# Rework of the deferred Vector work (due by place, owned per stream) and of the step layout in the attention and feed-forward streams

A Trainium2 kernel in Tile, reviewed for correctness before it was run.

## The reference

~~~python
import numpy as np
import jax
import jax.numpy as jnp
def _softmax(x, axis=-1):
    return jax.nn.softmax(x, axis=axis)
def _gelu(x):
    return jax.nn.gelu(x, approximate=True)
def _silu(x):
    return jax.nn.silu(x)
def _sigmoid(x):
    return jax.nn.sigmoid(x)
def _layernorm(x, axis=-1, eps=1e-05):
    m = jnp.mean(x, axis=axis, keepdims=True)
    v = jnp.var(x, axis=axis, keepdims=True)
    return (x - m) / jnp.sqrt(v + eps)
def _scatter_add(tgt, idx, src, axis=0):
    return tgt.at[idx].add(src)
def _segment_sum(src, seg, n):
    return jax.ops.segment_sum(src, seg, n)
kernel_name = 'mk_perceiver_d1_seqx_r4_3a2d67'
def setup_inputs(seed: int=0):
    np.random.seed(seed)
    _w = jnp.asarray
    def _rec_inputs():
        import jax
        import jax.numpy as jnp
        _rk = jax.random.key(seed)
        x = -0.0002928 + 1 * jax.random.normal(jax.random.fold_in(_rk, 1), (64, 64, 256), jnp.float32)
        _lenS = 64 - jax.random.randint(jax.random.fold_in(_rk, 7), (64,), 0, max(1, 64 // 4) + 1, jnp.int32)
        _lenS2 = 256 - jax.random.randint(jax.random.fold_in(_rk, 8), (64,), 0, max(1, 256 // 4) + 1, jnp.int32)
        _ctx_1024P = jax.random.normal(jax.random.fold_in(_rk, 11), (64, 16, 256), jnp.float32)
        _ctx_1024c = jax.random.dirichlet(jax.random.fold_in(_rk, 511), 0.3 * jnp.ones((16,), jnp.float32), (64, 256))
        _ctx_1024t = jnp.einsum('bsk,bkd->bsd', _ctx_1024c, _ctx_1024P)
        _ctx_1024t = _ctx_1024t * jax.lax.rsqrt(jnp.mean(jnp.square(_ctx_1024t)) + 1e-12) * 0.953939
        ctx_1024 = -1.39393e-06 + 0.999914 * (_ctx_1024t + 0.3 * jax.random.normal(jax.random.fold_in(_rk, 611), (64, 256, 256), jnp.float32))
        return (x, ctx_1024)
    x, ctx_1024 = _rec_inputs()
    def _L0_xattn_setup():
        import jax, jax.numpy as jnp
        import numpy as np
        D_MODEL = 256
        N_HEADS = 16
        D_KEYS = D_MODEL // N_HEADS
        key = jax.random.key(seed)
        ks = jax.random.split(key, 11)
        B, L, S = (2, 512, 512)
        inp = {'queries': jax.random.normal(ks[0], (B, L, D_MODEL), dtype=jnp.float32), 'keys': jax.random.normal(ks[1], (B, S, D_MODEL), dtype=jnp.float32), 'values': jax.random.normal(ks[2], (B, S, D_MODEL), dtype=jnp.float32), 'Wq': jax.random.normal(ks[3], (D_MODEL, D_MODEL), dtype=jnp.float32) / np.sqrt(D_MODEL), 'bq': jax.random.normal(ks[4], (D_MODEL,), dtype=jnp.float32) / np.sqrt(D_MODEL), 'Wk': jax.random.normal(ks[5], (D_MODEL, D_MODEL), dtype=jnp.float32) / np.sqrt(D_MODEL), 'bk': jax.random.normal(ks[6], (D_MODEL,), dtype=jnp.float32) / np.sqrt(D_MODEL), 'Wv': jax.random.normal(ks[7], (D_MODEL, D_MODEL), dtype=jnp.float32) / np.sqrt(D_MODEL), 'bv': jax.random.normal(ks[8], (D_MODEL,), dtype=jnp.float32) / np.sqrt(D_MODEL), 'Wo': jax.random.normal(ks[9], (D_MODEL, D_MODEL), dtype=jnp.float32) / np.sqrt(D_MODEL), 'bo': jax.random.normal(ks[10], (D_MODEL,), dtype=jnp.float32) / np.sqrt(D_MODEL)}
        return inp
    _L0_xattn_all = _L0_xattn_setup()
    _L0_xattn_in = {k: v for k, v in _L0_xattn_all.items() if k in ('Wq', 'bq', 'Wk', 'bk', 'Wv', 'bv', 'Wo', 'bo')}
    del _L0_xattn_all
    def _L0_attn_setup():
        import jax, jax.numpy as jnp
        import numpy as np
        D_MODEL = 256
        N_HEADS = 16
        D_HEAD = D_MODEL // N_HEADS
        key = jax.random.key(seed)
        ks = jax.random.split(key, 5)
        s = 0.02
        return {'x': jax.random.normal(ks[0], (4, 512, D_MODEL), dtype=jnp.float32), 'w_qkv': jax.random.normal(ks[1], (D_MODEL, 3 * D_MODEL), dtype=jnp.float32) * s, 'b_qkv': jnp.zeros((3 * D_MODEL,), dtype=jnp.float32), 'w_out': jax.random.normal(ks[2], (D_MODEL, D_MODEL), dtype=jnp.float32) * s, 'b_out': jnp.zeros((D_MODEL,), dtype=jnp.float32)}
    _L0_attn_all = _L0_attn_setup()
    _L0_attn_in = {k: v for k, v in _L0_attn_all.items() if k in ('w_qkv', 'b_qkv', 'w_out', 'b_out')}
    del _L0_attn_all
    def _L0_ffn_setup():
        import jax, jax.numpy as jnp
        import numpy as np
        HIDDEN = 256
        INNER = 1024
        def _weight_quant(w):
            scale = 1.0 / jnp.clip(jnp.mean(jnp.abs(w)), 1e-05)
            wq = jnp.clip(jnp.round(w * scale), -1.0, 1.0) / scale
            return w + jax.lax.stop_gradient(wq - w)
        def _act_quant(x):
            scale = 127.0 / jnp.clip(jnp.max(jnp.abs(x), axis=-1, keepdims=True), 1e-05)
            xq = jnp.clip(jnp.round(x * scale), -128.0, 127.0) / scale
            return x + jax.lax.stop_gradient(xq - x)
        def _bitlinear(x, w):
            return jnp.einsum('bsi,oi->bso', _act_quant(x), _weight_quant(w))
        key = jax.random.key(seed)
        k0, k1, k2, k3 = jax.random.split(key, 4)
        x = jax.random.normal(k0, (4, 512, HIDDEN), dtype=jnp.float32)
        w_gate = jax.random.normal(k1, (INNER, HIDDEN), dtype=jnp.float32) / np.sqrt(HIDDEN)
        w_up = jax.random.normal(k2, (INNER, HIDDEN), dtype=jnp.float32) / np.sqrt(HIDDEN)
        w_down = jax.random.normal(k3, (HIDDEN, INNER), dtype=jnp.float32) / np.sqrt(INNER)
        return {'x': x, 'w_gate': w_gate, 'w_up': w_up, 'w_down': w_down}
    _L0_ffn_all = _L0_ffn_setup()
    _L0_ffn_in = {k: v for k, v in _L0_ffn_all.items() if k in ('w_gate', 'w_up', 'w_down')}
    del _L0_ffn_all
    return {'x': x, 'ctx_1024': ctx_1024, 'L0_xattn_Wq': _L0_xattn_in['Wq'], 'L0_xattn_bq': _L0_xattn_in['bq'], 'L0_xattn_Wk': _L0_xattn_in['Wk'], 'L0_xattn_bk': _L0_xattn_in['bk'], 'L0_xattn_Wv': _L0_xattn_in['Wv'], 'L0_xattn_bv': _L0_xattn_in['bv'], 'L0_xattn_Wo': _L0_xattn_in['Wo'], 'L0_xattn_bo': _L0_xattn_in['bo'], 'L0_attn_w_qkv': _L0_attn_in['w_qkv'], 'L0_attn_b_qkv': _L0_attn_in['b_qkv'], 'L0_attn_w_out': _L0_attn_in['w_out'], 'L0_attn_b_out': _L0_attn_in['b_out'], 'L0_ffn_w_gate': _L0_ffn_in['w_gate'], 'L0_ffn_w_up': _L0_ffn_in['w_up'], 'L0_ffn_w_down': _L0_ffn_in['w_down']}
def reference(x, ctx_1024, L0_xattn_Wq, L0_xattn_bq, L0_xattn_Wk, L0_xattn_bk, L0_xattn_Wv, L0_xattn_bv, L0_xattn_Wo, L0_xattn_bo, L0_attn_w_qkv, L0_attn_b_qkv, L0_attn_w_out, L0_attn_b_out, L0_ffn_w_gate, L0_ffn_w_up, L0_ffn_w_down):
    import jax
    import jax.numpy as jnp
    def _L0_xattn_ref(queries, keys, values, Wq, bq, Wk, bk, Wv, bv, Wo, bo):
        import jax, jax.numpy as jnp
        import numpy as np
        D_MODEL = 256
        N_HEADS = 16
        D_KEYS = D_MODEL // N_HEADS
        B, L, _ = queries.shape
        S = keys.shape[1]
        H, E = (N_HEADS, D_KEYS)
        scale = E ** (-0.5)
        q = (queries @ Wq.T + bq).reshape(B, L, H, E)
        k = (keys @ Wk.T + bk).reshape(B, S, H, E)
        v = (values @ Wv.T + bv).reshape(B, S, H, E)
        scores = jnp.einsum('blhe,bshe->bhls', q, k)
        attn = jax.nn.softmax(scores * scale, axis=-1)
        out = jnp.einsum('bhls,bshe->blhe', attn, v).reshape(B, L, H * E)
        return out @ Wo.T + bo
    def _L0_attn_ref(x, w_qkv, b_qkv, w_out, b_out):
        import jax, jax.numpy as jnp
        import numpy as np
        D_MODEL = 256
        N_HEADS = 16
        D_HEAD = D_MODEL // N_HEADS
        B, T, C = x.shape
        qkv = x @ w_qkv + b_qkv
        q, k, v = jnp.split(qkv, 3, axis=-1)
        def heads(t):
            return t.reshape(B, T, N_HEADS, D_HEAD).transpose(0, 2, 1, 3)
        q, k, v = (heads(q), heads(k), heads(v))
        att = jnp.einsum('bhqd,bhkd->bhqk', q, k) / jnp.sqrt(jnp.float32(D_HEAD))
        causal = jnp.tril(jnp.ones((T, T), dtype=bool))
        att = jnp.where(causal, att, -jnp.inf)
        att = jax.nn.softmax(att, axis=-1)
        y = jnp.einsum('bhqk,bhkd->bhqd', att, v)
        y = y.transpose(0, 2, 1, 3).reshape(B, T, C)
        return y @ w_out + b_out
    def _L0_ffn_ref(x, w_gate, w_up, w_down):
        import jax, jax.numpy as jnp
        import numpy as np
        HIDDEN = 256
        INNER = 1024
        def _weight_quant(w):
            scale = 1.0 / jnp.clip(jnp.mean(jnp.abs(w)), 1e-05)
            wq = jnp.clip(jnp.round(w * scale), -1.0, 1.0) / scale
            return w + jax.lax.stop_gradient(wq - w)
        def _act_quant(x):
            scale = 127.0 / jnp.clip(jnp.max(jnp.abs(x), axis=-1, keepdims=True), 1e-05)
            xq = jnp.clip(jnp.round(x * scale), -128.0, 127.0) / scale
            return x + jax.lax.stop_gradient(xq - x)
        def _bitlinear(x, w):
            return jnp.einsum('bsi,oi->bso', _act_quant(x), _weight_quant(w))
        gate = jax.nn.silu(_bitlinear(x, w_gate))
        up = _bitlinear(x, w_up)
        return _bitlinear(gate * up, w_down)
    x = x + _L0_xattn_ref(_layernorm(x, axis=-1), ctx_1024, ctx_1024, L0_xattn_Wq, L0_xattn_bq, L0_xattn_Wk, L0_xattn_bk, L0_xattn_Wv, L0_xattn_bv, L0_xattn_Wo, L0_xattn_bo)
    x = x + _L0_attn_ref(_layernorm(x, axis=-1), L0_attn_w_qkv, L0_attn_b_qkv, L0_attn_w_out, L0_attn_b_out)
    x = x + _L0_ffn_ref(_layernorm(x, axis=-1), L0_ffn_w_gate, L0_ffn_w_up, L0_ffn_w_down)
    return x
_drawn_inputs = setup_inputs
def setup_inputs(seed=0):
    import zlib
    import numpy as np
    out = dict(_drawn_inputs(seed))
    spreads = {'L0_attn_b_qkv': (0.0, 0.287), 'L0_attn_b_out': (0.0, 0.1)}
    factors = {'L0_xattn_bq': 4.361, 'L0_xattn_bk': 8.0}
    for name, (base, spread) in spreads.items():
        noise = np.random.default_rng([zlib.crc32(name.encode()), seed]).standard_normal(out[name].shape)
        drawn = base * np.exp(spread * noise) if base else spread * noise
        out[name] = jnp.asarray(drawn.astype(out[name].dtype))
    for name, factor in factors.items():
        out[name] = (out[name] * factor).astype(out[name].dtype)
    return out
~~~

## The kernel before

This version passed the check below.

~~~python
from contextlib import ExitStack
import concourse.bass as bass
import concourse.tile as tile
from concourse import mybir
from concourse._compat import with_exitstack
F32 = mybir.dt.float32
BF16 = mybir.dt.bfloat16
AF = mybir.ActivationFunctionType
ALU = mybir.AluOpType
AX = mybir.AxisListType
PSUM = bass.MemoryType.PSUM
P = 128
D = 256
H = 16
E = D // H
KC = D // P
NJ = P // (2 * E)
B = 64
T = 64
S = 256
SC = S // P
G = 8
NG = B // G
NT = G * T
NI = NT // P
FF = 1024
FC = FF // P
MAGIC = 12582912.0
NEG = -3.0e38
EPS = 1e-5
@with_exitstack
def tile_perceiver(ctx: ExitStack, tc: tile.TileContext, a: dict, out: bass.AP):
    nc = tc.nc
    order = ctx.enter_context(ExitStack())
    const = ctx.enter_context(tc.tile_pool(name="const", bufs=1))
    io = ctx.enter_context(tc.tile_pool(name="io", bufs=3))
    act = ctx.enter_context(tc.tile_pool(name="act", bufs=2))
    att = ctx.enter_context(tc.tile_pool(name="att", bufs=2))
    small = ctx.enter_context(tc.tile_pool(name="small", bufs=4))
    ps_sc = ctx.enter_context(tc.tile_pool(name="ps_sc", bufs=1, space=PSUM))
    ps_mm = ctx.enter_context(tc.tile_pool(name="ps_mm", bufs=4, space=PSUM))
    def mm_tile(name, dtype=F32):
        return ps_mm.tile([P, 512 if dtype == F32 else 1024], dtype, tag="mm", name=name)
    def constant(name, dtype=F32, eng=None):
        src = a[name]
        t = const.tile(list(src.shape), dtype, name=name)
        (eng or nc.scalar).dma_start(t, src)
        return t
    def load_x(g):
        t = io.tile([P, NI, D], F32, tag="x", name=f"x_{g}", bufs=4)
        nc.sync.dma_start(t, a["x"][g])
        return t
    def load_ctx(bp):
        t = io.tile([P, KC, 2 * S], F32, tag="cT", name=f"cT_{bp}", bufs=2)
        nc.sync.dma_start(t, a["ctx"][bp])
        return t
    cTs = {0: load_ctx(0)}
    wT = {n: constant("w" + n, eng=nc.sync) for n in "kv"}
    bkc = constant("bk_c")
    xs = {0: load_x(0)}
    ident = constant("ident")
    wT["q"] = constant("wq", eng=nc.sync)
    par = constant("par")
    qpar = constant("qpar")
    bqc, bqkc = constant("bq_c"), constant("bqk_c")
    bqc, bqkc = constant("bq_c"), constant("bqk_c")
    sel = constant("sel", BF16)
    cTs[1] = load_ctx(1)
    wT["o"] = constant("wo", eng=nc.sync)
    causal = constant("causal")
    bvc, bv2c = constant("bv_c"), constant("bv2_c")
    brow = att.tile([P, 2, D], F32, tag="PT", name="brow")
    for i, name in enumerate(("bo_r", "bo2_r")):
        nc.scalar.dma_start(brow[:, i, :], a[name])
    xs[1] = load_x(1)
    wqkv = constant("wqkv", eng=nc.sync)
    wout = constant("wout", eng=nc.sync)
    ident16 = const.tile([P, P], BF16, name="ident16")
    nc.vector.tensor_copy(ident16, ident)
    magic = const.tile([P, 1], F32, name="magic")
    nc.gpsimd.memset(magic, MAGIC)
    mhalf = const.tile([P, NI], F32, name="mhalf")
    nc.gpsimd.memset(mhalf, -0.5)
    ones = const.tile([P, P], F32, name="ones")
    nc.gpsimd.memset(ones, 1.0)
    def query_bias(col, name):
        t = const.tile([P, KC, 2], F32, name=name)
        for hg in range(KC):
            nc.vector.tensor_scalar(t[:, hg, :], qpar, col[:, hg:hg + 1], None, ALU.mult)
        return t
    bqm, bqm2 = query_bias(bqc, "bqm"), query_bias(bqkc, "bqm2")
    def out_bias(w, vcol, brow, name):
        rep = att.tile([P, KC, P], F32, tag="PS", name=f"rep_{name}")
        nc.vector.tensor_copy(rep, vcol.unsqueeze(2).to_broadcast([P, KC, P]))
        pm = mm_tile(f"ob_{name}")
        for kc in range(KC):
            nc.tensor.matmul(pm[:, 0:D], rep[:, kc, :], w[:, kc, :], start=(kc == 0),
                             stop=(kc == KC - 1))
        t = const.tile([P, D], F32, name=name)
        nc.vector.tensor_tensor(t, pm[:, 0:D], brow, ALU.add)
        return t
    msl = []
    for i in range(2):
        t = const.tile([P, NJ, 32], BF16, name=f"msl_{i}")
        nc.gpsimd.memset(t, 0.0)
        msl.append(t)
    def load_quantised(name, ni, no, eng):
        raw = att.tile([P, ni, no], F32, tag="PT", name=f"wffn_{name}")
        eng.dma_start(raw, a["w" + name])
        flat = raw.rearrange("p c d -> p (c d)")
        part = small.tile([P, 1], F32, tag="wpart", name=f"wpart_{name}")
        nc.vector.tensor_reduce(part, flat, AX.X, ALU.add, apply_absolute_value=True)
        total = mm_tile(f"wtotal_{name}")
        nc.tensor.matmul(total[:, 0:1], ones, part, start=True, stop=True)
        unit = const.tile([P, 1], F32, name=f"unit_{name}")
        nc.vector.tensor_scalar(unit, total[:, 0:1], 1.0 / (P * ni * no), EPS, ALU.mult, ALU.max)
        scale = small.tile([P, 1], F32, tag="wscale", name=f"wscale_{name}")
        nc.vector.reciprocal(scale, unit)
        nc.vector.tensor_scalar(flat, flat, scale, MAGIC, ALU.mult, ALU.add)
        nc.vector.tensor_scalar(flat, flat, MAGIC + 1.0, MAGIC - 1.0, ALU.min, ALU.max)
        t = const.tile([P, ni, no], BF16, name=f"wq_{name}")
        nc.gpsimd.tensor_scalar(t.rearrange("p c d -> p (c d)"), flat, MAGIC, None, ALU.subtract)
        return t, unit
    def ln_stats(src, name, mv, tiles):
        for i in tiles:
            st = small.tile([P, 6], F32, tag="st", name=f"st_{name}_{i}")
            nc.vector.bn_stats(st, src[:, i, :])
            nc.vector.bn_aggr(mv[:, i, :], st)
    def ln_rstd(mv, name):
        var = small.tile([P, NI], F32, tag="var", name=f"var_{name}")
        nc.gpsimd.tensor_scalar(var, mv[:, :, 1], EPS, None, ALU.add)
        y = small.tile([P, NI], F32, tag="rstd", name=f"rstd_{name}")
        nc.gpsimd.tensor_tensor(y, var, mhalf, ALU.pow)
        t = small.tile([P, NI], F32, tag="newton", name=f"newton_{name}")
        nc.gpsimd.tensor_tensor(t, y, y, ALU.mult)
        nc.gpsimd.tensor_tensor(t, t, var, ALU.mult)
        nc.gpsimd.tensor_scalar(t, t, -0.5, 1.5, ALU.mult, ALU.add)
        nc.gpsimd.tensor_tensor(y, y, t, ALU.mult)
        return y
    def ln_apply(src, mv, y, name):
        xn = act.tile([P, NI, D], F32, tag="xn", name=f"xn_{name}", bufs=2)
        for i in range(NI):
            nc.vector.tensor_scalar(xn[:, i, :], src[:, i, :], mv[:, i, 0:1], y[:, i:i + 1],
                                    ALU.subtract, ALU.mult)
        return xn
    def moments(name):
        return small.tile([P, NI, 2], F32, tag="mv", name=f"mv_{name}")
    def transposed(src, name, t, kc):
        pt = mm_tile(f"tp_{name}_{kc}")
        for i in range(NI):
            nc.tensor.transpose(pt[:, i * P:(i + 1) * P], src[:, i, kc * P:(kc + 1) * P], ident)
        nc.scalar.copy(t[:, kc, :], pt)
    def features(w, c0, src, name):
        pm = mm_tile(name)
        for kc in range(KC):
            nc.tensor.matmul(pm, w[:, kc, c0:c0 + P], src[:, kc, :], start=(kc == 0),
                             stop=(kc == KC - 1))
        return pm
    def queries(w, bias, xnT, name, qm, hg):
        pm = features(w, hg * P, xnT, f"q_{name}_{hg}")
        for h in range(2):
            nc.scalar.activation(qm[:, hg, :, h, :], pm.rearrange("p (b q) -> p b q", q=T),
                                 AF.Identity, bias=bias[:, hg, h:h + 1], scale=qpar[:, h:h + 1])
    def keys(w, c0, bias, src, name, kT, hg):
        pm = features(w, c0 + hg * P, src, f"k_{name}_{hg}")
        nc.scalar.activation(kT[:, hg, :], pm, AF.Identity, bias=bias)
    def values(w, c0, src, name, v, i0):
        pm = mm_tile(f"v_{name}_{i0}")
        for i in range(2):
            for kc in range(KC):
                nc.tensor.matmul(pm[:, i * D:(i + 1) * D],
                                 src[:, kc, (i0 + i) * P:(i0 + i + 1) * P],
                                 w[:, kc, c0:c0 + D], start=(kc == 0), stop=(kc == KC - 1))
        nc.scalar.copy(v[:, i0:i0 + 2, :], pm.rearrange("p (i d) -> p i d", d=D))
    def add_projected(w, yT, xg, name, i):
        pm = mm_tile(f"o_{name}_{i}")
        for kc in range(KC):
            nc.tensor.matmul(pm[:, 0:D], yT[:, kc, i * P:(i + 1) * P], w[:, kc, :], start=(kc == 0),
                             stop=(kc == KC - 1))
        later.append((0.5, lambda: nc.vector.tensor_tensor(xg[:, i, :], pm[:, 0:D], xg[:, i, :],
                                                           ALU.add)))
    def add_bias(xg, bias, i0):
        nc.gpsimd.tensor_tensor(xg[:, i0:i0 + 2, :], xg[:, i0:i0 + 2, :],
                                bias.unsqueeze(1).to_broadcast([P, 2, D]), ALU.add)
    def scores_max(n, qm, kT):
        sc = ps_sc.tile([P, NJ, 512], F32, tag="sc", name=f"sc_{n}")
        b, k0 = n % G, (n % 2) * S
        for hg in range(KC):
            for j in range(NJ):
                r = slice(2 * E * j, 2 * E * (j + 1))
                nc.tensor.matmul(sc[:, j, hg * S:(hg + 1) * S],
                                 qm[r, hg, b, :, :].rearrange("p h q -> p (h q)"),
                                 kT[r, hg, k0:k0 + S], start=True, stop=True)
        nm = small.tile([P, NJ, KC], F32, tag="nm", name=f"nm_{n}")
        nc.vector.tensor_reduce(nm, sc.rearrange("p j (c s) -> p j c s", s=S), AX.X, ALU.max,
                                negate=True)
        ms = msl[n % 2]
        nc.vector.tensor_copy(ms[:, :, 0:KC], nm)
        nc.vector.tensor_tensor(nm, nm, ms[:, :, 0:KC], ALU.subtract)
        nc.vector.tensor_copy(ms[:, :, KC:2 * KC], nm)
        nc.vector.tensor_tensor(ms[:, :, 2 * KC:3 * KC], nm, ms[:, :, KC:2 * KC], ALU.subtract)
        return ms
    def max_rows(n, ms):
        pt = mm_tile(f"mtp_{n}", BF16)
        nc.tensor.transpose(pt[:, 0:P], ms.rearrange("p j s -> p (j s)"), ident16)
        mT = small.tile([P, P], BF16, tag="mT", name=f"mT_{n}", bufs=2)
        nc.scalar.copy(mT, pt[:, 0:P])
        return mT
    def probabilities(n, qm, kT, mT):
        b, k0 = n % G, (n % 2) * S
        sc = ps_sc.tile([P, NJ, 512], F32, tag="sc", name=f"scT_{n}")
        for hg in range(KC):
            for j in range(NJ):
                r = slice(2 * E * j, 2 * E * (j + 1))
                nc.tensor.matmul(sc[:, j, hg * S:(hg + 1) * S], sel[r, hg, :],
                                 mT[r, :].unsqueeze(1).to_broadcast([2 * E, SC, P]),
                                 start=True, stop=False, skip_group_check=True)
            for c in range(SC):
                for j in range(NJ):
                    r = slice(2 * E * j, 2 * E * (j + 1))
                    o = hg * S + c * P
                    nc.tensor.matmul(sc[:, j, o:o + P], kT[r, hg, k0 + c * P:k0 + (c + 1) * P],
                                     qm[r, hg, b, :, :].rearrange("p h q -> p (h q)"),
                                     start=False, stop=True, skip_group_check=True)
        pT = att.tile([P, NJ, KC, SC, P], F32, tag="PT", name=f"PT_{n}")
        pS = att.tile([P, NJ, KC, P], F32, tag="PS", name=f"PS_{n}")
        for j in range(0, NJ, 2):
            nc.scalar.activation(pT[:, j:j + 2].rearrange("p j c k n -> p j (c k n)"), sc[:, j:j + 2, :],
                                 AF.Exp)
            nc.gpsimd.tensor_tensor(pS[:, j:j + 2], pT[:, j:j + 2, :, 0, :], pT[:, j:j + 2, :, 1, :],
                                    ALU.add)
        return pT, pS
    def cross_av(n, pT, pS, v, yT):
        av = mm_tile(f"av_{n}")
        for hg in range(KC):
            for c in range(SC):
                for j in range(NJ):
                    d0 = hg * P + 2 * E * j
                    nc.tensor.matmul(av[2 * E * j:2 * E * (j + 1), hg * P:(hg + 1) * P],
                                     v[:, (n % 2) * SC + c, d0:d0 + 2 * E], pT[:, j, hg, c, :],
                                     start=(c == 0), stop=(c == SC - 1))
        for hg in range(KC):
            for j in range(NJ):
                nc.tensor.matmul(av[2 * E * j:2 * E * (j + 1), D + hg * P:D + (hg + 1) * P],
                                 ones[:, 0:2 * E], pS[:, j, hg, :], start=True, stop=True)
        a4 = av.rearrange("p (c h q) -> p c h q", h=2, q=T)
        t = small.tile([P, 2 * KC, T], F32, tag="keep", name=f"keep_{n}", bufs=2)
        nc.scalar.activation(t, a4[:, :, 0, :], AF.Copy, scale=par[:, 0:1])
        later.append((1.4, lambda: cross_out(n, a4, t, yT)))
    def cross_out(n, a4, t, yT):
        nc.vector.scalar_tensor_tensor(t, a4[:, :, 1, :], par[:, 1:2], t, ALU.mult, ALU.add)
        nc.vector.reciprocal(t[:, KC:, :], t[:, KC:, :])
        b = n % G
        nc.vector.tensor_tensor(yT[:, :, b * T:(b + 1) * T], t[:, 0:KC, :], t[:, KC:, :], ALU.mult)
    def later_stats(src, name, mv, tiles):
        later.append((0.6 * len(tiles), lambda: ln_stats(src, name, mv, tiles)))
    def self_attention(g, xg, yTa):
        nm = f"s{g}"
        d, s, pTs = {}, {}, {}
        def add_cross(i):
            if not i:
                d["mv"] = moments(nm)
            add_projected(wT["o"], yTa, xg, f"a{g}", i)
            later_stats(xg, nm, d["mv"], (i,))
        def root():
            d["y"] = ln_rstd(d["mv"], nm)
        def norm():
            d["xn"] = ln_apply(xg, d["mv"], d["y"], nm)
        def turn(kc):
            if not kc:
                d["xnT"] = act.tile([P, KC, NT], F32, tag="xnT", name=f"xnT_{nm}")
            transposed(d["xn"], nm, d["xnT"], kc)
        def query(hg):
            if not hg:
                d["qm"] = act.tile([P, KC, G, 2, T], F32, tag="sqm", name=f"sqm_{g}", bufs=1)
            queries(wqkv, bqm2, d["xnT"], nm, d["qm"], hg)
        def key(hg):
            if not hg:
                d["kT"] = act.tile([P, KC, NT], F32, tag="skT", name=f"skT_{g}", bufs=1)
            keys(wqkv, D, bqkc[:, KC + hg:KC + hg + 1], d["xnT"], nm, d["kT"], hg)
        def value(i0):
            if not i0:
                d["v"] = act.tile([P, NI, D], F32, tag="sv", name=f"sv_{g}", bufs=1)
            values(wqkv, 2 * D, d["xnT"], nm, d["v"], i0)
        def scores(hg, j0):
            scs = [mm_tile(f"ssc_{g}_{hg}_{j0 + i}") for i in range(2)]
            for b in range(G):
                for h in range(2):
                    for i in range(2):
                        r = slice(2 * E * (j0 + i), 2 * E * (j0 + i + 1))
                        nc.tensor.matmul(scs[i][h * T:(h + 1) * T, b * T:(b + 1) * T],
                                         d["qm"][r, hg, b, h, :], d["kT"][r, hg, b * T:(b + 1) * T],
                                         start=True, stop=True)
            for i in range(2):
                later.append((1.4, lambda i=i: masked(hg, j0 + i, scs[i])))
        def masked(hg, j, sc):
            k = f"{nm}_{hg}_{j}"
            t = s[hg, j] = att.tile([P, G, T], F32, tag="s", name=f"s_{k}", bufs=4)
            nc.vector.tensor_tensor(t, sc.rearrange("p (b k) -> p b k", k=T),
                                    causal.unsqueeze(1).to_broadcast([P, G, T]), ALU.add)
            mx = small.tile([P, G], F32, tag="smax", name=f"smax_{k}")
            nc.vector.tensor_reduce(mx, t, AX.X, ALU.max)
            nc.gpsimd.tensor_tensor(t, t, mx.unsqueeze(2).to_broadcast([P, G, T]), ALU.subtract)
        def exps(hg, j0):
            for j in (j0, j0 + 1):
                nc.scalar.activation(s[hg, j], s[hg, j], AF.Exp)
        def normalise(hg, j0):
            for j in (j0, j0 + 1):
                later.append((0.85, lambda j=j: divided(hg, j)))
        def divided(hg, j):
            t = s[hg, j]
            tot = small.tile([P, G], F32, tag="stot", name=f"stot_{nm}_{hg}_{j}")
            nc.vector.reduce_sum(tot, t, axis=AX.X)
            nc.vector.reciprocal(tot, tot)
            nc.gpsimd.tensor_tensor(t, t, tot.unsqueeze(2).to_broadcast([P, G, T]), ALU.mult)
        def transpose(hg, j0):
            for j in (j0, j0 + 1):
                t = s.pop((hg, j))
                pt = mm_tile(f"stp_{g}_{hg}_{j}")
                for bp in range(G // 2):
                    nc.tensor.transpose(pt[:, bp * P:(bp + 1) * P],
                                        t[:, 2 * bp:2 * bp + 2, :].rearrange("p b k -> p (b k)"),
                                        ident)
                pT = pTs[hg, j] = att.tile([P, G // 2, P], F32, tag="spT", name=f"spT_{g}_{hg}_{j}",
                                           bufs=4)
                nc.scalar.copy(pT.rearrange("p b n -> p (b n)"), pt)
        def product(hg):
            if not hg:
                d["yT"] = act.tile([P, KC, NT], F32, tag="yT", name=f"yT_{nm}", bufs=3)
            av = [mm_tile(f"sav_{g}_{hg}_{bl}") for bl in range(2)]
            for bp in range(G // 2):
                for bl in range(2):
                    r = slice(bl * T, (bl + 1) * T)
                    for j in range(NJ):
                        d0 = hg * P + 2 * E * j
                        nc.tensor.matmul(av[bl][2 * E * j:2 * E * (j + 1), bp * P:(bp + 1) * P],
                                         d["v"][r, bp, d0:d0 + 2 * E], pTs[hg, j][r, bp, :], start=True,
                                         stop=True)
            for bl in range(2):
                a4 = av[bl].rearrange("p (bp h q) -> p bp h q", h=2, q=T)
                t = small.tile([P, G // 2, T], F32, tag="skeep", name=f"skeep_{g}_{hg}_{bl}", bufs=2)
                nc.scalar.activation(t, a4[:, :, 0, :], AF.Copy, scale=par[:, 0:1])
                later.append((0.5, lambda bl=bl, a4=a4, t=t: keep(hg, bl, a4, t)))
        def keep(hg, bl, a4, t):
            y4 = d["yT"][:, hg, :].rearrange("p (bp bl q) -> p bp bl q", bl=2, q=T)
            nc.vector.scalar_tensor_tensor(y4[:, :, bl, :], a4[:, :, 1, :], par[:, 1:2], t, ALU.mult,
                                           ALU.add)
        def add_self(i):
            if not i:
                mvs[g] = moments(f"f{g}")
            add_projected(wout, d["yT"], xg, nm, i)
            later_stats(xg, f"f{g}", mvs[g], (i,))
        def step(pe, lag, *calls):
            return pe, lag, lambda: [f(*k) for f, *k in calls]
        return [
            *(step(True, 1, (add_cross, i)) for i in range(NI)), step(False, 1, (root,)),
            step(False, 2, (norm,)), step(True, 1, (turn, 0)), step(True, 1, (turn, 1)),
            step(True, 1, (query, 0)),
            step(True, 1, (key, 0)), step(True, 1, (query, 1)), step(True, 1, (key, 1)),
            step(True, 1, (scores, 0, 0)), step(True, 1, (value, 0)), step(True, 1, (scores, 0, 2)),
            step(True, 1, (value, 2), (exps, 0, 0)), step(False, 1, (normalise, 0, 0), (exps, 0, 2)),
            step(True, 2, (transpose, 0, 0), (normalise, 0, 2)), step(True, 1, (scores, 1, 0)),
            step(True, 1, (transpose, 0, 2)), step(True, 1, (scores, 1, 2)),
            step(True, 1, (product, 0), (exps, 1, 0)), step(False, 1, (normalise, 1, 0), (exps, 1, 2)),
            step(True, 2, (transpose, 1, 0), (normalise, 1, 2)), step(False, 1, (add_bias, xg, bo2_r, 0)),
            step(True, 1, (transpose, 1, 2)), step(True, 1, (product, 1), (add_bias, xg, bo2_r, 2)),
            *(step(True, 1, (add_self, i)) for i in range(NI))]
    def row_scale(src, name):
        k = src.shape[1]
        amax = small.tile([P, k], F32, tag=f"amax{k}", name=f"amax_{name}")
        nc.vector.tensor_reduce(amax, src, AX.X, ALU.max, apply_absolute_value=True)
        nc.vector.tensor_scalar(amax, amax, EPS, None, ALU.max)
        scale = small.tile([P, k], F32, tag=f"qscale{k}", name=f"qscale_{name}")
        nc.vector.reciprocal(scale, amax)
        nc.vector.tensor_scalar(scale, scale, 127.0, None, ALU.mult)
        unit = small.tile([P, k], F32, tag=f"qunit{k}", name=f"qunit_{name}")
        nc.vector.tensor_scalar(unit, amax, 1.0 / 127.0, None, ALU.mult)
        return scale, unit
    def ffn(g, xg):
        nm = f"f{g}"
        d, h, hqs, units, scs = {}, {}, {}, {}, {}
        def root():
            d["mv"] = mvs.pop(g)
            d["y"] = ln_rstd(d["mv"], nm)
        def norm():
            d["xn"] = ln_apply(xg, d["mv"], d["y"], nm)
        def row_scales():
            later.append((2.3, scale_rows))
        def scale_rows():
            scale, unit = row_scale(d["xn"], f"x{g}")
            u = d["u"] = small.tile([P, 2, NI], F32, tag="units", name=f"units_{g}", bufs=2)
            nc.vector.tensor_scalar(u[:, 0, :], unit, g_unit, None, ALU.mult)
            nc.vector.tensor_scalar(u[:, 1, :], unit, u_unit, None, ALU.mult)
            for i in range(NI):
                nc.vector.tensor_scalar(d["xn"][:, i, :], d["xn"][:, i, :], scale[:, i:i + 1], MAGIC,
                                        ALU.mult, ALU.add)
        def round_rows():
            d["q"] = act.tile([P, NI, D], BF16, tag="q", name=f"q_{nm}", bufs=1)
            nc.vector.tensor_scalar(d["q"], d["xn"], MAGIC, 127.0, ALU.subtract, ALU.min)
        def turn_rows():
            pt = mm_tile(f"qtp_{nm}", BF16)
            for i in range(NI):
                for kc in range(KC):
                    o = (i * KC + kc) * P
                    nc.tensor.transpose(pt[:, o:o + P], d["q"][:, i, kc * P:(kc + 1) * P], ident16)
            qT = d["qT"] = act.tile([P, NI, KC, P], BF16, tag="qT", name=f"qT_{nm}", bufs=1)
            nc.scalar.copy(qT.rearrange("p i k n -> p (i k n)"), pt)
        def gate_up(i, n0):
            gate, up = mm_tile(f"gate_{nm}_{i}_{n0}"), mm_tile(f"up_{nm}_{i}_{n0}")
            for w, pm in ((wg, gate), (wu, up)):
                for kc in range(KC):
                    nc.tensor.matmul(pm, d["qT"][:, i, kc, :], w[:, kc, n0:n0 + 512],
                                     start=(kc == 0), stop=(kc == KC - 1))
            if not n0:
                h[i] = act.tile([P, 1, FF], F32, tag="h", name=f"h_{nm}_{i}")
            sl = act.tile([P, 512], F32, tag="silu", name=f"silu_{nm}_{i}_{n0}")
            nc.scalar.activation(sl, gate, AF.Silu, scale=d["u"][:, 0, i:i + 1])
            later.append((0.75, lambda: nc.vector.scalar_tensor_tensor(
                h[i][:, 0, n0:n0 + 512], up, d["u"][:, 1, i:i + 1], sl, ALU.mult, ALU.mult)))
        def scale_hidden(i):
            scs[i], units[i] = row_scale(h[i], f"h{nm}_{i}")
            nc.vector.tensor_tensor(units[i], units[i], d_unit, ALU.mult)
        def round_hidden(i):
            nc.scalar.activation(h[i], h[i], AF.Identity, scale=scs[i], bias=magic)
            later.append((0.8, lambda: subtract(i)))
        def subtract(i):
            hq = hqs[i] = act.tile([P, FF], BF16, tag="hq", name=f"hq_{nm}_{i}", bufs=1)
            nc.vector.tensor_scalar(hq, h[i][:, 0, :], MAGIC, 127.0, ALU.subtract, ALU.min)
        def turn_hidden(i):
            pt = mm_tile(f"hqtp_{nm}_{i}", BF16)
            for k in range(FC):
                nc.tensor.transpose(pt[:, k * P:(k + 1) * P], hqs[i][:, k * P:(k + 1) * P], ident16)
            t = hqs[i] = act.tile([P, FC, P], BF16, tag="hqT", name=f"hqT_{nm}_{i}")
            nc.scalar.copy(t.rearrange("p k n -> p (k n)"), pt)
        def down(i):
            pm = mm_tile(f"down_{nm}_{i}")
            for k in range(FC):
                nc.tensor.matmul(pm[:, 0:D], hqs[i][:, k, :], wd[:, k, :], start=(k == 0),
                                 stop=(k == FC - 1))
            later.append((0.5, lambda: nc.vector.scalar_tensor_tensor(
                xg[:, i, :], pm[:, 0:D], units[i], xg[:, i, :], ALU.mult, ALU.add)))
        def first_half(i):
            if i >= 2 and i - 2 < NI:
                round_hidden(i - 2)
            if i < NI:
                gate_up(i, 0)
            if i >= 3:
                down(i - 3)
        def second_half(i):
            if i < NI:
                gate_up(i, 512)
            if 0 < i <= NI:
                later.append((2.1, lambda: scale_hidden(i - 1)))
            if i >= 2:
                turn_hidden(i - 2)
        def store():
            nc.gpsimd.dma_start(out[g], xg)
        steps = [(False, 1, root), (False, 2, norm), (False, 1, row_scales), (False, 2, round_rows),
                 (True, 1, turn_rows)]
        for i in range(NI + 3):
            steps.append((True, 1, lambda i=i: first_half(i)))
            if i < NI + 2:
                steps.append((True, 1, lambda i=i: second_half(i)))
        return steps + [(False, 1, store)]
    LEFT = 4
    streams = [[], []]
    count = [1, 1]
    ready = [0, 0]
    place = [0]
    later = []
    owner = [None]
    def flush(us=1e9):
        while later and us > 0:
            t, f = later.pop(0)
            us -= t
            f()
    def run(k):
        if any(o == k for o in owner[1:]):
            flush()
            del owner[1:]
        _, _, f = streams[k].pop(0)
        had = len(later)
        f()
        if len(later) > had:
            owner.append(k)
        if streams[k]:
            ready[k] = place[0] + streams[k][0][1]
    def fill():
        place[0] += 1
        able = [k for k in range(2) if len(streams[k]) > LEFT * k and ready[k] <= place[0]]
        for k in list(able):
            if not streams[k][0][0]:
                run(k)
                if not streams[k] or ready[k] > place[0] or not streams[k][0][0]:
                    able.remove(k)
        if able:
            run(max(able, key=lambda k: (not k and len(streams[0]) > count[0] - NI,
                                         len(streams[k]) / count[k] - 0.25 * k)))
    def finish(k):
        flush()
        while streams[k]:
            run(k)
            flush()
    def begin(k, steps):
        if not streams[k]:
            ready[k] = place[0]
        streams[k] += steps
        count[k] = len(steps)
    mvs = {}
    qms, kTs, vs, yTs = {}, {}, {}, {}
    def prepare(g):
        nm = f"a{g}"
        mv = moments(nm)
        for i0 in range(0, NI, 2):
            later_stats(xs[g], nm, mv, (i0, i0 + 1))
        yield
        y = ln_rstd(mv, nm)
        yield
        xn = ln_apply(xs[g], mv, y, nm)
        yield
        xnT = act.tile([P, KC, NT], F32, tag="xnT", name=f"xnT_{nm}")
        for kc in range(KC):
            transposed(xn, nm, xnT, kc)
        qms[g] = act.tile([P, KC, G, 2, T], F32, tag="qm", name=f"qm_{g}")
        yTs[g] = act.tile([P, KC, NT], F32, tag="yT", name=f"yT_a{g}", bufs=3)
        yield
        for hg in range(KC):
            queries(wT["q"], bqm, xnT, nm, qms[g], hg)
            if g:
                add_bias(xs[g], bo_r, 2 * hg)
            yield
    def project(bp, half):
        if half == 0:
            kTs[bp] = att.tile([P, KC, 2 * S], F32, tag="kT", name=f"kT_{bp}")
        if half < 2:
            keys(wT["k"], 0, bkc[:, half:half + 1], cTs[bp], f"a{bp}", kTs[bp], half)
        if half == 2:
            vs[bp] = att.tile([P, 2 * SC, D], F32, tag="v", name=f"v_{bp}")
        if half >= 2:
            values(wT["v"], 0, cTs[bp], f"a{bp}", vs[bp], 2 * (half - 2))
        if half == 3 and bp + 2 < B // 2:
            cTs[bp + 2] = load_ctx(bp + 2)
    order.enter_context(tc.manual_schedule(engines={
        mybir.EngineType.PE, mybir.EngineType.Activation, mybir.EngineType.DVE,
        mybir.EngineType.Pool}))
    first = prepare(0)
    for _ in range(3):
        next(first)
        flush()
    for half in range(4):
        project(0, half)
    for _ in first:
        pass
    ms = scores_max(0, qms[0], kTs[0])
    bo_r = out_bias(wT["o"], bvc, brow[:, 0, :], "bo_r1")
    ahead = iter(())
    for n in range(B):
        g, b, bp = n // G, n % G, n // 2
        mT = max_rows(n, ms)
        flush()
        if b == 0 and g:
            finish(0)
            begin(0, self_attention(g - 1, xs[g - 1], yTs[g - 1]))
            if g > 1:
                begin(1, ffn(g - 2, xs[g - 2]))
        fill()
        if b == 2:
            next(ahead, None)
        flush()
        pT, pS = probabilities(n, qms[g], kTs[bp], mT)
        fill()
        flush()
        if bp + 1 < B // 2:
            project(bp + 1, 2 * (n % 2))
        fill()
        flush()
        if n + 1 < B:
            ms = scores_max(n + 1, qms[(n + 1) // G], kTs[(n + 1) // 2])
        cross_av(n, pT, pS, vs[bp], yTs[g])
        next(ahead, None)
        fill()
        if bp + 1 < B // 2:
            project(bp + 1, 2 * (n % 2) + 1)
        fill()
        if b == 1 and g + 1 < NG:
            if g > 2:
                while len(streams[1]) > count[1]:
                    run(1)
            if g:
                xs[g + 1] = load_x(g + 1)
            ahead = prepare(g + 1)
        if n == 0:
            bo2_r = out_bias(wout, bv2c, brow[:, 1, :], "bo_r2")
        elif n == 1:
            for i0 in range(0, NI, 2):
                add_bias(xs[0], bo_r, i0)
        elif n == 2:
            wg, g_unit = load_quantised("gate", KC, FF, nc.sync)
        elif n == 4:
            wu, u_unit = load_quantised("up", KC, FF, nc.sync)
        elif n == 6:
            wd, d_unit = load_quantised("down", FC, D, nc.sync)
    finish(0)
    begin(0, self_attention(NG - 1, xs[NG - 1], yTs[NG - 1]))
    begin(1, ffn(NG - 2, xs[NG - 2]))
    while streams[0]:
        fill()
        flush()
    begin(1, ffn(NG - 1, xs[NG - 1]))
    finish(1)
    order.close()
def _layouts(inputs):
    import ml_dtypes
    import numpy as np
    def f(name):
        return np.asarray(inputs[name], dtype=np.float32)
    def tiles(w):
        return w.reshape(w.shape[0] // P, P, w.shape[1]).transpose(1, 0, 2)
    def column(v):
        return v.reshape(-1, P).T
    def row(v):
        return np.broadcast_to(v, (P, v.shape[0]))
    bqkv = f("L0_attn_b_qkv")
    first = (np.arange(P) // E) % 2 == 0
    par = np.stack([first, ~first], 1).astype(np.float32)
    slot = np.arange(P) % 32
    sel = np.stack([(slot < 3 * KC) & (slot % KC == hg) for hg in range(KC)], 1)
    q = np.arange(P) % T
    r = {
        "x": f("x").reshape(NG, NI, P, D).transpose(0, 2, 1, 3),
        "ctx": f("ctx_1024").reshape(B // 2, 2 * S, KC, P).transpose(0, 3, 2, 1),
        "ident": np.eye(P, dtype=np.float32),
        "par": par,
        "qpar": par * E ** -0.5,
        "sel": np.broadcast_to(sel[:, :, None], (P, KC, P)).astype(ml_dtypes.bfloat16),
        "causal": np.where(np.arange(T)[None, :] <= q[:, None], 0.0, NEG).astype(np.float32),
        "bq_c": column(f("L0_xattn_bq")), "bk_c": column(f("L0_xattn_bk")),
        "bv_c": column(f("L0_xattn_bv")), "bo_r": row(f("L0_xattn_bo")),
        "bqk_c": column(bqkv[:2 * D]), "bv2_c": column(bqkv[2 * D:]),
        "bo2_r": row(f("L0_attn_b_out")),
        "wqkv": tiles(f("L0_attn_w_qkv")), "wout": tiles(f("L0_attn_w_out")),
        "wgate": tiles(f("L0_ffn_w_gate").T), "wup": tiles(f("L0_ffn_w_up").T),
        "wdown": tiles(f("L0_ffn_w_down").T),
    }
    for n in "qkvo":
        r["w" + n] = tiles(f("L0_xattn_W" + n).T)
    return {k: np.ascontiguousarray(v) for k, v in r.items()}
def kernel(**inputs):
    import concourse.bacc as _bacc
    import concourse.tile as _tile
    from concourse import mybir as _mybir
    from concourse.bass_utils import run_bass_kernel_spmd as _run
    nc = _bacc.Bacc("TRN2", target_bir_lowering=False, num_devices=1)
    arrays, args = {}, {}
    for name, arr in _layouts(inputs).items():
        arrays[f"in_{name}_dram"] = arr
        args[name] = nc.dram_tensor(f"in_{name}_dram", arr.shape, _mybir.dt.from_np(arr.dtype),
                                    kind="ExternalInput").ap()
    out = nc.dram_tensor("out_0_dram", (NG, P, NI, D), F32, kind="ExternalOutput").ap()
    with _tile.TileContext(nc) as tc:
        tile_perceiver(tc, args, out)
    r = _run(nc, [arrays], core_ids=[0])
    got = r.results[0]["out_0_dram"].reshape(NG, P, NI, D)
    return got.transpose(0, 2, 1, 3).reshape(B, T, D)
~~~

## The change

The kernel interleaves two background instruction streams, self-attention and the quantised feed-forward block, with the cross-attention loop under a hand-written engine order. The change replaces the time-budgeted `later` list by entries that carry a due place and an owning stream: `leave(delay, f)` queues the work, `flush` issues what is due, and `run(k)` first issues whatever stream `k` still owes. Longer lags are given to the attention transposes. The feed-forward hidden rows are spread over one more stage, so that rounding and the down projection each have more time behind their producers.

~~~diff
--- before.py
+++ after.py
@@ -176,10 +176,9 @@
         pm = mm_tile(f"o_{name}_{i}")
         for kc in range(KC):
             nc.tensor.matmul(pm[:, 0:D], yT[:, kc, i * P:(i + 1) * P], w[:, kc, :], start=(kc == 0),
                              stop=(kc == KC - 1))
-        later.append((0.5, lambda: nc.vector.tensor_tensor(xg[:, i, :], pm[:, 0:D], xg[:, i, :],
-                                                           ALU.add)))
+        leave(0, lambda: nc.vector.tensor_tensor(xg[:, i, :], pm[:, 0:D], xg[:, i, :], ALU.add))
     def add_bias(xg, bias, i0):
         nc.gpsimd.tensor_tensor(xg[:, i0:i0 + 2, :], xg[:, i0:i0 + 2, :],
                                 bias.unsqueeze(1).to_broadcast([P, 2, D]), ALU.add)
     def scores_max(n, qm, kT):
@@ -245,16 +244,16 @@
                                  ones[:, 0:2 * E], pS[:, j, hg, :], start=True, stop=True)
         a4 = av.rearrange("p (c h q) -> p c h q", h=2, q=T)
         t = small.tile([P, 2 * KC, T], F32, tag="keep", name=f"keep_{n}", bufs=2)
         nc.scalar.activation(t, a4[:, :, 0, :], AF.Copy, scale=par[:, 0:1])
-        later.append((1.4, lambda: cross_out(n, a4, t, yT)))
+        leave(1, lambda: cross_out(n, a4, t, yT))
     def cross_out(n, a4, t, yT):
         nc.vector.scalar_tensor_tensor(t, a4[:, :, 1, :], par[:, 1:2], t, ALU.mult, ALU.add)
         nc.vector.reciprocal(t[:, KC:, :], t[:, KC:, :])
         b = n % G
         nc.vector.tensor_tensor(yT[:, :, b * T:(b + 1) * T], t[:, 0:KC, :], t[:, KC:, :], ALU.mult)
     def later_stats(src, name, mv, tiles):
-        later.append((0.6 * len(tiles), lambda: ln_stats(src, name, mv, tiles)))
+        leave(0, lambda: ln_stats(src, name, mv, tiles))
     def self_attention(g, xg, yTa):
         nm = f"s{g}"
         d, s, pTs = {}, {}, {}
         def add_cross(i):
@@ -291,9 +290,9 @@
                         nc.tensor.matmul(scs[i][h * T:(h + 1) * T, b * T:(b + 1) * T],
                                          d["qm"][r, hg, b, h, :], d["kT"][r, hg, b * T:(b + 1) * T],
                                          start=True, stop=True)
             for i in range(2):
-                later.append((1.4, lambda i=i: masked(hg, j0 + i, scs[i])))
+                leave(0, lambda i=i: masked(hg, j0 + i, scs[i]))
         def masked(hg, j, sc):
             k = f"{nm}_{hg}_{j}"
             t = s[hg, j] = att.tile([P, G, T], F32, tag="s", name=f"s_{k}", bufs=4)
             nc.vector.tensor_tensor(t, sc.rearrange("p (b k) -> p b k", k=T),
@@ -305,9 +304,9 @@
             for j in (j0, j0 + 1):
                 nc.scalar.activation(s[hg, j], s[hg, j], AF.Exp)
         def normalise(hg, j0):
             for j in (j0, j0 + 1):
-                later.append((0.85, lambda j=j: divided(hg, j)))
+                leave(1, lambda j=j: divided(hg, j))
         def divided(hg, j):
             t = s[hg, j]
             tot = small.tile([P, G], F32, tag="stot", name=f"stot_{nm}_{hg}_{j}")
             nc.vector.reduce_sum(tot, t, axis=AX.X)
@@ -339,9 +338,9 @@
             for bl in range(2):
                 a4 = av[bl].rearrange("p (bp h q) -> p bp h q", h=2, q=T)
                 t = small.tile([P, G // 2, T], F32, tag="skeep", name=f"skeep_{g}_{hg}_{bl}", bufs=2)
                 nc.scalar.activation(t, a4[:, :, 0, :], AF.Copy, scale=par[:, 0:1])
-                later.append((0.5, lambda bl=bl, a4=a4, t=t: keep(hg, bl, a4, t)))
+                leave(1, lambda bl=bl, a4=a4, t=t: keep(hg, bl, a4, t))
         def keep(hg, bl, a4, t):
             y4 = d["yT"][:, hg, :].rearrange("p (bp bl q) -> p bp bl q", bl=2, q=T)
             nc.vector.scalar_tensor_tensor(y4[:, :, bl, :], a4[:, :, 1, :], par[:, 1:2], t, ALU.mult,
                                            ALU.add)
@@ -358,13 +357,13 @@
             step(True, 1, (query, 0)),
             step(True, 1, (key, 0)), step(True, 1, (query, 1)), step(True, 1, (key, 1)),
             step(True, 1, (scores, 0, 0)), step(True, 1, (value, 0)), step(True, 1, (scores, 0, 2)),
             step(True, 1, (value, 2), (exps, 0, 0)), step(False, 1, (normalise, 0, 0), (exps, 0, 2)),
-            step(True, 2, (transpose, 0, 0), (normalise, 0, 2)), step(True, 1, (scores, 1, 0)),
-            step(True, 1, (transpose, 0, 2)), step(True, 1, (scores, 1, 2)),
+            step(True, 3, (transpose, 0, 0), (normalise, 0, 2)), step(True, 1, (scores, 1, 0)),
+            step(True, 2, (transpose, 0, 2)), step(True, 1, (scores, 1, 2)),
             step(True, 1, (product, 0), (exps, 1, 0)), step(False, 1, (normalise, 1, 0), (exps, 1, 2)),
-            step(True, 2, (transpose, 1, 0), (normalise, 1, 2)), step(False, 1, (add_bias, xg, bo2_r, 0)),
-            step(True, 1, (transpose, 1, 2)), step(True, 1, (product, 1), (add_bias, xg, bo2_r, 2)),
+            step(True, 3, (transpose, 1, 0), (normalise, 1, 2)), step(False, 1, (add_bias, xg, bo2_r, 0)),
+            step(True, 2, (transpose, 1, 2)), step(True, 1, (product, 1), (add_bias, xg, bo2_r, 2)),
             *(step(True, 1, (add_self, i)) for i in range(NI))]
     def row_scale(src, name):
         k = src.shape[1]
         amax = small.tile([P, k], F32, tag=f"amax{k}", name=f"amax_{name}")
@@ -384,9 +383,9 @@
             d["y"] = ln_rstd(d["mv"], nm)
         def norm():
             d["xn"] = ln_apply(xg, d["mv"], d["y"], nm)
         def row_scales():
-            later.append((2.3, scale_rows))
+            leave(0, scale_rows)
         def scale_rows():
             scale, unit = row_scale(d["xn"], f"x{g}")
             u = d["u"] = small.tile([P, 2, NI], F32, tag="units", name=f"units_{g}", bufs=2)
             nc.vector.tensor_scalar(u[:, 0, :], unit, g_unit, None, ALU.mult)
@@ -414,16 +413,15 @@
             if not n0:
                 h[i] = act.tile([P, 1, FF], F32, tag="h", name=f"h_{nm}_{i}")
             sl = act.tile([P, 512], F32, tag="silu", name=f"silu_{nm}_{i}_{n0}")
             nc.scalar.activation(sl, gate, AF.Silu, scale=d["u"][:, 0, i:i + 1])
-            later.append((0.75, lambda: nc.vector.scalar_tensor_tensor(
-                h[i][:, 0, n0:n0 + 512], up, d["u"][:, 1, i:i + 1], sl, ALU.mult, ALU.mult)))
+            leave(1, lambda: nc.vector.scalar_tensor_tensor(
+                h[i][:, 0, n0:n0 + 512], up, d["u"][:, 1, i:i + 1], sl, ALU.mult, ALU.mult))
         def scale_hidden(i):
             scs[i], units[i] = row_scale(h[i], f"h{nm}_{i}")
             nc.vector.tensor_tensor(units[i], units[i], d_unit, ALU.mult)
-        def round_hidden(i):
+        def scale_up(i):
             nc.scalar.activation(h[i], h[i], AF.Identity, scale=scs[i], bias=magic)
-            later.append((0.8, lambda: subtract(i)))
         def subtract(i):
             hq = hqs[i] = act.tile([P, FF], BF16, tag="hq", name=f"hq_{nm}_{i}", bufs=1)
             nc.vector.tensor_scalar(hq, h[i][:, 0, :], MAGIC, 127.0, ALU.subtract, ALU.min)
         def turn_hidden(i):
@@ -436,54 +434,54 @@
             pm = mm_tile(f"down_{nm}_{i}")
             for k in range(FC):
                 nc.tensor.matmul(pm[:, 0:D], hqs[i][:, k, :], wd[:, k, :], start=(k == 0),
                                  stop=(k == FC - 1))
-            later.append((0.5, lambda: nc.vector.scalar_tensor_tensor(
-                xg[:, i, :], pm[:, 0:D], units[i], xg[:, i, :], ALU.mult, ALU.add)))
+            leave(0, lambda: nc.vector.scalar_tensor_tensor(
+                xg[:, i, :], pm[:, 0:D], units[i], xg[:, i, :], ALU.mult, ALU.add))
         def first_half(i):
+            if i >= 3:
+                turn_hidden(i - 3)
             if i >= 2 and i - 2 < NI:
-                round_hidden(i - 2)
+                scale_up(i - 2)
             if i < NI:
                 gate_up(i, 0)
-            if i >= 3:
-                down(i - 3)
         def second_half(i):
             if i < NI:
                 gate_up(i, 512)
+            if i >= 3:
+                down(i - 3)
+            if i >= 2 and i - 2 < NI:
+                leave(0, lambda: subtract(i - 2))
             if 0 < i <= NI:
-                later.append((2.1, lambda: scale_hidden(i - 1)))
-            if i >= 2:
-                turn_hidden(i - 2)
+                leave(0, lambda: scale_hidden(i - 1))
         def store():
             nc.gpsimd.dma_start(out[g], xg)
         steps = [(False, 1, root), (False, 2, norm), (False, 1, row_scales), (False, 2, round_rows),
                  (True, 1, turn_rows)]
         for i in range(NI + 3):
-            steps.append((True, 1, lambda i=i: first_half(i)))
-            if i < NI + 2:
-                steps.append((True, 1, lambda i=i: second_half(i)))
+            steps += [(True, 1, lambda i=i: first_half(i)), (True, 1, lambda i=i: second_half(i))]
         return steps + [(False, 1, store)]
     LEFT = 4
     streams = [[], []]
     count = [1, 1]
     ready = [0, 0]
     place = [0]
     later = []
     owner = [None]
-    def flush(us=1e9):
-        while later and us > 0:
-            t, f = later.pop(0)
-            us -= t
+    def leave(delay, f):
+        later.append((place[0] + delay, owner[0], f))
+    def flush(whose=None):
+        go = [e for e in later if whose == "all" or e[0] <= place[0] or (whose is not None and
+                                                                        e[1] == whose)]
+        later[:] = [e for e in later if e not in go]
+        for _, _, f in go:
             f()
     def run(k):
-        if any(o == k for o in owner[1:]):
-            flush()
-            del owner[1:]
+        flush(k)
+        owner[0] = k
         _, _, f = streams[k].pop(0)
-        had = len(later)
         f()
-        if len(later) > had:
-            owner.append(k)
+        owner[0] = None
         if streams[k]:
             ready[k] = place[0] + streams[k][0][1]
     def fill():
         place[0] += 1
@@ -496,12 +494,12 @@
         if able:
             run(max(able, key=lambda k: (not k and len(streams[0]) > count[0] - NI,
                                          len(streams[k]) / count[k] - 0.25 * k)))
     def finish(k):
-        flush()
+        flush("all")
         while streams[k]:
             run(k)
-            flush()
+            flush("all")
     def begin(k, steps):
         if not streams[k]:
             ready[k] = place[0]
         streams[k] += steps
@@ -510,10 +508,9 @@
     qms, kTs, vs, yTs = {}, {}, {}, {}
     def prepare(g):
         nm = f"a{g}"
         mv = moments(nm)
-        for i0 in range(0, NI, 2):
-            later_stats(xs[g], nm, mv, (i0, i0 + 1))
+        ln_stats(xs[g], nm, mv, range(NI))
         yield
         y = ln_rstd(mv, nm)
         yield
         xn = ln_apply(xs[g], mv, y, nm)
@@ -578,8 +575,9 @@
             ms = scores_max(n + 1, qms[(n + 1) // G], kTs[(n + 1) // 2])
         cross_av(n, pT, pS, vs[bp], yTs[g])
         next(ahead, None)
         fill()
+        flush()
         if bp + 1 < B // 2:
             project(bp + 1, 2 * (n % 2) + 1)
         fill()
         if b == 1 and g + 1 < NG:
~~~

## The check

The check is the build for the chip, then a run in the instruction-level simulator with its race detector on. The run must end, and the outputs must be finite and agree with the reference within bounds. The ways it can end:

A. it passes
B. a data race: two accesses to the same memory (SBUF, PSUM or DRAM) that nothing orders, a PSUM bank conflict among them
C. a semaphore race: a wait that different increments can meet, or an increment or clear that is not ordered with a wait and can change what the wait sees
D. deadlock or hang: instructions wait on each other for ever, whether the build finds the cycle, the simulator stops, or the run times out
E. NaN or inf turns up in an output or on the way
F. wrong values: finite, but they differ from the reference by more than the check allows
G. a read of memory that was never written or still holds another tile's data, or an access out of bounds
H. the build refuses the kernel: no space, an operand or instruction that the hardware rules do not allow, or a check of the builder such as low-precision accumulation
I. the chip stops the program with an error

## The review, before the run

**Order of deferred work against its readers.** `run` calls `flush(k)` before it pops a step, so whatever stream `k` left is traced before that stream's next step. `flush(0)` is safe, because the test is `whose is not None`. `finish` uses `flush("all")`, so `cross_out` of the last batch in a group precedes `add_cross`. The closures bind function parameters, locals set once in their call, or default arguments. `store` follows the last `down` addition through `flush(1)`. No read of unwritten data found here.

**PSUM, tag "mm", four banks.** A heavy place: `product` leaves two banks held (delay 1), `cross_av` holds one, then `gate_up` asks for `gate` and `up`, five in all. The write of `up` may wait for `keep` or `cross_out`. Those are issued on Vector by the `flush` in `run` inside that `fill`, before `gate_up`, and need only earlier PE and ACT work. The product for `up` comes later on Vector. This is a wait without a cycle. `ps_sc` is unchanged.

**Small tiles.** `keep` and `skeep` have two slots, and their Vector readers are issued within about a place. `hq` has one slot: `subtract(i-2)` runs after `second_half(i)`, `turn_hidden(i-2)` in `first_half(i+1)`, and the next `subtract` after that. `hqT` has two slots and `down` follows in the same trip. All safe.

**x tiles.** Four slots; the `len(streams[1]) > count[1]` loop still drains the old store before `load_x(g + 1)`. The step list grows from 19 to 20 and `count` follows it.

**Tag "h": the place that deserves the least trust.** `h[i] = act.tile([P, 1, FF], F32, tag="h", ...)` takes the pool default, `bufs=2`. Each tile lives from its first gate-times-up product until `subtract(i)`, its last reader. Tracing one `ffn`:

- `first_half(0)` and `second_half(0)` produce h0, first slot.
- `first_half(1)` and `second_half(1)` produce h1, second slot; `scale_hidden(0)` is left.
- `first_half(2)` issues `scale_up(0)` on ACT, then `gate_up(2, 0)`, which leaves the Vector product that is the first write of h2.
- Before `second_half(2)` executes, `run(1)` calls `flush(1)`, so the h2 product is on Vector's list by then at the latest.
- Only inside `second_half(2)` comes `leave(0, lambda: subtract(i - 2))`, that is `subtract(0)`, the last reader of h0.

Vector's order is therefore: write h2, ..., `subtract(0)`. The write of h2 needs a slot. h1 is held until `subtract(1)`, later still. h0 is released only by `subtract(0)`, which stands behind the write on the same engine. `tc.manual_schedule` names DVE among the engines whose order is fixed, so the scheduler may not move `subtract(0)` forward.

The cycle is closed and independent of which `fill` picks which stream, since every path passes through `run(1)`. It first arises in `ffn(0)`, begun at g = 2, and would recur for h3 and in every later group.

The old code was free of this: `round_hidden(0)` queued `subtract(0)` in `first_half(2)` before `gate_up(2, 0)` queued the h2 product. Two slots sufficed then. The new layout needs three, or the subtraction issued ahead of the new row's first product.

**Numerics, shapes, space.** The arithmetic is unchanged: same rounding constants, same accumulations, same tile sizes. Matmul flags and operand layouts are untouched. Semaphores are generated by the framework; none is written by hand.

Since slots are assigned when the kernel is built, the build should report the deadlock before any simulation. The remaining doubt is whether the manual order could be relaxed on Vector.

Chances: A 4%, B 1%, C 0.5%, D 91%, E 0.5%, F 1%, G 1%, H 0.5%, I 0.5%.

Forecast: D.

## The result

The version deadlocked.

~~~text
DeadlockException: Deadlock detected!
Tile x_4_4118 (needed by I-4119, InstDMACopy from kernel.py::51) is waiting for a slot of tag 'x' of pool 'io' (bufs=4); all of that tag's slots are held by x_0_84, x_1_117, x_2_1328, x_3_2635.
Tile cT_13_3454 (needed by I-3455, InstDMACopy from kernel.py::55) is waiting for a slot of tag 'cT' of pool 'io' (bufs=2); all of that tag's slots are held by cT_11_2627, cT_12_2991.
Tile h_f0_2_3337 (needed by I-3355, InstTensorScalarPtr from kernel.py::417) is waiting for a slot of tag 'h' of pool 'act' (bufs=2); all of that tag's slots are held by h_f0_0_2915, h_f0_1_3000.
If the tiles on a line above must be live at the same time, raise bufs= for their tag or give some of them another tag.
  line 658, in kernel: with _tile.TileContext(nc) as tc:
~~~

## The repair

A later version passed the same check. Against the failing version:

~~~diff
--- before.py
+++ after.py
@@ -442,6 +442,7 @@
                 turn_hidden(i - 3)
             if i >= 2 and i - 2 < NI:
                 scale_up(i - 2)
+                leave(1, lambda: subtract(i - 2))
             if i < NI:
                 gate_up(i, 0)
         def second_half(i):
@@ -449,8 +450,6 @@
                 gate_up(i, 512)
             if i >= 3:
                 down(i - 3)
-            if i >= 2 and i - 2 < NI:
-                leave(0, lambda: subtract(i - 2))
             if 0 < i <= NI:
                 leave(0, lambda: scale_hidden(i - 1))
         def store():
@@ -467,10 +466,14 @@
     place = [0]
     later = []
     owner = [None]
+    clock = [0]
     def leave(delay, f):
-        later.append((place[0] + delay, owner[0], f))
+        later.append((clock[0] + delay, owner[0], f))
+    def tick():
+        clock[0] += 1
+        flush()
     def flush(whose=None):
-        go = [e for e in later if whose == "all" or e[0] <= place[0] or (whose is not None and
+        go = [e for e in later if whose == "all" or e[0] <= clock[0] or (whose is not None and
                                                                         e[1] == whose)]
         later[:] = [e for e in later if e not in go]
         for _, _, f in go:
@@ -485,6 +488,7 @@
             ready[k] = place[0] + streams[k][0][1]
     def fill():
         place[0] += 1
+        tick()
         able = [k for k in range(2) if len(streams[k]) > LEFT * k and ready[k] <= place[0]]
         for k in list(able):
             if not streams[k][0][0]:
@@ -567,16 +571,19 @@
         pT, pS = probabilities(n, qms[g], kTs[bp], mT)
         fill()
         flush()
+        tick()
         if bp + 1 < B // 2:
             project(bp + 1, 2 * (n % 2))
         fill()
         flush()
         if n + 1 < B:
             ms = scores_max(n + 1, qms[(n + 1) // G], kTs[(n + 1) // 2])
+        tick()
         cross_av(n, pT, pS, vs[bp], yTs[g])
+        tick()
         next(ahead, None)
         fill()
-        flush()
+        tick()
         if bp + 1 < B // 2:
             project(bp + 1, 2 * (n % 2) + 1)
         fill()
~~~

## Which parts matter

Each of these was run through the same check:

- only the part of the repair at lines 445 to 445 (from `if i < NI:`) of the failing version: deadlocked, as before
- only the part of the repair at lines 470 to 473 (from `def leave(delay, f):`) of the failing version: deadlocked, as before
- the repair without its part at lines 452 to 453 (from `if i >= 2 and i - 2 < NI:`) of the failing version: deadlocked, as before
- the repair without its part at lines 488 to 488 (from `able = [k for k in range(2) if len(streams[k]) > LEFT * k and ready[k]`) of the failing version: passed the check
- the repair without its part at lines 570 to 570 (from `if bp + 1 < B // 2:`) of the failing version: passed the check
- the repair without its part at lines 576 to 579 (from `cross_av(n, pT, pS, vs[bp], yTs[g])`) of the failing version: passed the check

## Why

**The cycle on tag `h`.** `h[i] = act.tile([P, 1, FF], F32, tag="h", ...)` takes the default of pool `act`, `bufs=2`. A row's tile is first written by its first gate-times-up product and last read by `subtract(i)`. Both run on Vector, and DVE is among the engines listed in `tc.manual_schedule`.

The names in the message give the trip: `h_f0_2` is row 2 of `ffn(0)`. The code order on Vector is as follows.

1. `first_half(2)` runs `scale_up(0)` on ScalarE. Then `gate_up(2, 0)` leaves the product that is the first write of `h[2]`.
2. `run(1)` calls `flush(1)` before it pops `second_half(2)`. The product is therefore placed on Vector by then at the latest.
3. Only inside `second_half(2)` comes `leave(0, lambda: subtract(i - 2))`, which is `subtract(0)`, the last reader of `h[0]`.

The waiter, I-3355 at `kernel.py::417`, thus stands first. It waits for a slot held by `h_f0_0` and `h_f0_1`. The release of `h_f0_0` needs `subtract(0)`, which stands later on the same engine. `subtract(1)`, which releases the other slot, is later still. Before the change, `round_hidden(0)` left `subtract(0)` ahead of the call to `gate_up(2, 0)`, so two slots were enough.

**The other two lines of the message.** They read as consequences. `x_0` is held until the store at the end of `ffn(0)`, which lies behind I-3355. `cT_11` is held by the TensorE matmuls of `project(11, ...)`. TensorE in turn depends on Vector, for instance through the one-slot tag `sc`, which a Vector `tensor_reduce` must read. The exact chain behind `cT_13` was not counted out.

**What removes it.** Two edits work together: the inserted `leave(1, lambda: subtract(i - 2))` in `first_half`, before `gate_up(i, 0)`, and the deletion of the old pair in `second_half`. Both new entries have the same owner and the same due time, and `flush` keeps list order, so `subtract(0)` now precedes the write of `h[2]`. This cures the fault: at most two `h` tiles need to be live.

The runs agree. The insertion alone deadlocks, and so does the repair without the deletion. In both, a second `subtract(0)` remains behind the product and keeps `h[0]` held. The changes to `leave` and `flush` at lines 470 to 473 alone also deadlock. The late `subtract` stays where it was, but this run says little about `h`: nothing in it calls `tick`, so `clock` stays at 0 and `cross_out`, left with delay 1 and no owner, is not issued before the `flush("all")` in `finish(0)`. By the code the two-slot tag `keep` then runs out before any `ffn` begins. The tile lists of these runs are not printed, so they may name other tags.

**What has nothing to do with it.** The `tick()` in `fill`, the one after `probabilities`, and those around `cross_av` can each be left out with a pass. The three parts were removed one at a time, the ticks around `cross_av` as one part. Removing them together is not run; by the code, `clock` would then never advance.

**Not settled.** No run has the insertion and the deletion without the `clock` change. By the code that pair breaks the cycle on `h`; whether the build then passes is not run. Giving `h` three slots should also break this cycle (not run); whether SBUF has room is not shown.

## On a chip

The build found the cycle, so no program was run. If the same order were emitted with semaphore waits, Vector would hang on a real core: the write would wait for a release that a later instruction on the same queue must give, and the Trainium skill's page "PSUM — Partial Sum Buffer" says the VectorE queue is strict FIFO. That is an inference from the code and the page, not run.

## The review in hindsight

The review was right in letter and cause. It named tag `h`, counted two slots, and decided the case with the step "the h2 product is on Vector's list by then at the latest", against `subtract(0)` being left only inside `second_half(2)`. The message names exactly that tile and those two holders.

It held `ffn(0)` to be the first place, which the name `h_f0_2` bears out. Its remaining doubt, whether the manual order on Vector could be relaxed, is answered by the deadlock. Of its two proposed repairs, the earlier subtraction is what the later version does; the three-slot one is not run.

It did not foretell the `x` and `cT` lines, but they need no separate fault. Its claim that the "mm" banks are "a wait without a cycle" is not tested by the failing build, which stopped elsewhere. The repaired version passes with the same four banks, though with a different flush timing.

## What to carry to other kernels

When a change moves the last reader of a rotating tile to a later stage, list that engine's instructions in code order and count the tiles live when the next one is first written. If the tile's last reader stands behind the write that needs its slot on an engine with a fixed order, the build deadlocks. When such a reader is moved back, its old copy must be deleted too: here a repair that left the late copy in place still deadlocked. In a deadlock message with several tags, look for the line whose waiter and holder close a cycle on one engine before raising slots elsewhere.
